# A change to a kernel

A Trainium2 kernel in raw Bass. Each change is traced through the code before it is run; then its result is given, and at the end why.

## The inputs

From the reference program:

~~~python
kernel_name = 'mk_vit_tower_postln_d1_tok_img256_r4_4946d8'
~~~

The reference program's inputs, by name, type and shape:

~~~text
x: float32 [32, 64, 64, 1]
L0_tok_p_w: float32 [3, 32]
L0_tok_p_b: float32 [32]
L0_tok_fw1: float32 [4, 32, 32, 12, 12, 2]
L0_tok_fw2: float32 [4, 32, 32, 12, 12, 2]
L0_tok_w_w: float32 [4, 32, 32]
L0_tok_w_b: float32 [4, 32]
L0_tok_bn_g: float32 [4, 32]
L0_tok_bn_b: float32 [4, 32]
L0_tok_q_w: float32 [32, 1]
L0_tok_q_b: float32 [1]
L0_attn_Wq: float32 [4, 64, 64]
L0_attn_Wk: float32 [4, 64, 64]
L0_attn_Wv: float32 [4, 64, 64]
L0_attn_Wo: float32 [4, 64, 64]
L0_attn_bo: float32 [4, 64]
L0_attn_ln1_g: float32 [4, 64]
L0_attn_ln1_b: float32 [4, 64]
L0_attn_W1: float32 [4, 64, 256]
L0_attn_b1: float32 [4, 256]
L0_attn_W2: float32 [4, 256, 64]
L0_attn_b2: float32 [4, 64]
L0_attn_ln2_g: float32 [4, 64]
L0_attn_ln2_b: float32 [4, 64]
L0_ffn_sW1: float32 [64, 64]
L0_ffn_sb1: float32 [64]
L0_ffn_sW2: float32 [64, 128]
L0_ffn_sb2: float32 [128]
L0_ffn_sW3: float32 [128, 64]
L0_ffn_sb3: float32 [64]
L0_ffn_eW1: float32 [4, 64, 128]
L0_ffn_eb1: float32 [4, 128]
L0_ffn_eW2: float32 [4, 128, 64]
L0_ffn_eb2: float32 [4, 64]
L0_ffn_eW3: float32 [4, 64, 64]
L0_ffn_eb3: float32 [4, 64]
L0_ffn_gW: float32 [64, 4]
L0_ffn_gb: float32 [4]
~~~

## The kernel

This version passes the check below. Parts that the changes do not touch are left out, as marked.

~~~python
import numpy as np
import concourse.bass as bass
from concourse import mybir
from contextlib import ExitStack
LAYERS = 4
BATCH = 32
S = 64
CH = 32
MODES = 12
Q = 32
P = 128
PAIRS = BATCH // 2
EPS = 1e-5
T_FWD_Y, T_FRONT_Y, T_FWD_X, T_INV_X, T_INV_Y, T_AVERAGE, T_FIRST, T_PICK, T_SIGN, T_ALL = \
    0, 64, 128, 640, 896, 1024, 1152, 1280, 1312, 1313
# ... lines 16 to 21 stand in the diff
    return 16 * a + 4 * quadrant + c if layout == 0 else 16 * quadrant + 4 * a + c
def last_layer_tables():
    two_pi = 2.0 * np.pi / S
    pixels = BATCH * S * S
    weigh = np.zeros((2, 2, CH, 49))
    weigh[..., 0:32] = 4.0 / pixels
    weigh[..., 31] *= 12 * 2 * 512
    weigh[..., 32:44] = 4.0 * 2.0 / (pixels * S * S)
    weigh[0, ..., 32] /= 2.0
    weigh[0, ..., 38] /= 4.0
    for part, s in ((0, 1.0), (1, -1.0)):
        weigh[0, part, :, 44] = 4.0 * 0.5 * s / (pixels * S * S)
# ... lines 34 to 46 left out
    ky = np.arange(MODES)
# ... lines 48 to 57 left out
def constants():
    two_pi = 2.0 * np.pi / S
    y = np.arange(S)
    ky = np.arange(MODES)
# ... lines 62 to 71 left out
    fwd_x = np.zeros((2, 2, 2, 2, 4, 8, 2, 2, Q))
# ... lines 73 to 93 left out
    for t in range(4):
        for par in range(2):
            inv_y[t, par, 0:6, 0, t % 2] = (weight * cy).T[par::2]
            inv_y[t, par, 0:6, 1, t % 2] = -(weight * sy).T[par::2]
    average = np.tile(np.eye(CH), (4, 4)) / 4.0
    first = np.zeros((P, P))
    first[0:CH] = 1.0
    pick = np.zeros((P, Q))
    for q in range(4):
        pick[q * Q:(q + 1) * Q, 8 * q] = 1.0
    sign = np.tile(np.repeat([1.0, -1.0], CH), 2)[:, None]
    table = np.concatenate([
        fwd_y, front_y.reshape(P, 2 * Q),
        fwd_x.reshape(4, P, P).transpose(1, 0, 2).reshape(P, 4 * P),
# ... lines 108 to 147 stand in the diff
    f32 = mybir.dt.float32
    ALU = mybir.AluOpType
    ACT = mybir.ActivationFunctionType
    X_AXIS = mybir.AxisListType.X
    L = LAYERS
    RING = 4
    KW = MODES * 2 * CH
    KYP = MODES // 2
    OCT = 4
    QUADS = 8
    UNITS = 4 * OCT
    FU = PAIRS // 2
    BLK = 16 * 2 * S
# ... lines 161 to 164 left out
    with ExitStack() as ctx:
        def sb(name, shape):
            return ctx.enter_context(nc.sbuf_tensor(name, shape, f32))
        def sem(name):
            return ctx.enter_context(nc.semaphore(name))
        V = sb("V", [P, 16 * BATCH * S])
        MZ = sb("MZ", [P, MODES * 512])
        A = sb("A", [P, 8192])
        r_ky = sb("r_ky", [P, RING * MODES * 2 * CH])
        tab = sb("tab", [P, T_ALL])
        wts = sb("wts", [P, W_PARAMS + N_PARAMS])
        lift_w = sb("lift_w", [P, CH])
# ... lines 177 to 182 left out
        fwd_x = [[tab[:, T_FWD_X + P * (2 * a + r):T_FWD_X + P * (2 * a + r + 1)] for r in range(2)] for a in range(2)]
# ... lines 184 to 190 left out
        lift = work[:, 0:P]
        conv_w = [wts[:, W_CONV + CH * l:W_CONV + CH * (l + 1)] for l in range(L)]
        w_bias, bn_gain, bn_bias = ([wts[:, W_PARAMS + L * k + l:W_PARAMS + L * k + l + 1] for l in range(L)] for k in range(3))
        q_gain, q_bias = (wts[:, W_PARAMS + 3 * L + i:W_PARAMS + 3 * L + i + 1] for i in range(2))
        Vk = V[:, :].rearrange("p (k n) -> p k n", k=16)
        Vm = V[:, :].rearrange("p (m r n) -> p m r n", m=4, r=4)
        T = [A[:, BLK * i:BLK * (i + 1)] for i in range(3)]
        Y = A[:, 6144:8192]
        G = [A[:, 2048 * i:2048 * (i + 1)] for i in range(4)]
# ... lines 200 to 209 stand in the diff
        acc, conv_2 = work[:, 241:291], work[:, 291:355]
        late = A[:, 7680:7680 + N_LATE]
        gather, last_y, last_x = late[:, 0:192], late[:, 192:320], late[:, 320:448]
        NO = 2 * MODES * BATCH
        left_over = A[:, 6144:6144 + 6 * 24]
        O = [A[:, 6144 + NO * k:6144 + NO * (k + 1)] if k < 2 else r_ky[:, NO * (k - 2):NO * (k - 1)] for k in range(KYP)]
        project, flat, half_way = MZ[:, 0:192], MZ[:, 256:512], MZ[:, 512:1536]
        def modes_of(i):
            return bank(i, 2).rearrange("p (h n) -> p h n", h=2)[:, :, 0:MODES * BATCH]
        def half_of_x(quad):
            return 4 * (1 - quad % 2) if quad < 2 else 4 * (quad % 2)
# ... lines 221 to 228 stand in the diff
        s_lspec = sem("s_lspec")
        s_min = sem("s_min")
        s_relu = sem("s_relu")
        s_T = sem("s_T")
        s_fy = sem("s_fy")
        s_Y = sem("s_Y")
# ... lines 235 to 241 stand in the diff
        s_X = sem("s_X")
        s_G = sem("s_G")
        s_half = sem("s_half")
        s_U = sem("s_U")
# ... lines 246 to 280 left out
        def at_least(eng, s, n):
            if n > 0:
                eng.wait_ge(s, n)
        block = ctx.enter_context(nc.Block())
        @block.sync
# ... lines 286 to 316 stand in the diff
                    sp.dma_start(work[:, 0:N_WORK], table[:, T_WORK:T_LATE]).then_inc(s_work, 16)
                    sp.dma_start(conv_t, weights[:, P + W_PARAMS + N_PARAMS:]).then_inc(s_work, 16)
                sp.wait_ge(s_fy, FU * l)
                for ky in range(RING, MODES):
                    load_modes(l, ky)
            sp.wait_ge(s_fx, PAIRS * (L - 1))
            sp.dma_start(late, table[:, T_LATE:T_DRAM]).then_inc(s_late, 16)
            for q in range(OCT):
                sp.wait_ge(s_ua, 2 * (q + 1))
                sp.wait_ge(s_uv, 2 * (q + 1))
# ... lines 327 to 358 stand in the diff
                nc.scalar.activation(pair, pair, ACT.Relu, bias=bias, scale=scale).then_inc(s_relu, 1)
            def squares(i):
                act.wait_ge(s_conv, i + 1)
                two = bank(6 if i < PIECES else 4 * (i % 2), 2)
                nc.scalar.activation(two, two, ACT.Square, bias=small[:, 18:19], accum_out=acc[:, i:i + 1]).then_inc(s_csq, 1)
            for l in range(L):
                if l == L - 1:
                    break
                if l:
                    act.wait_ge(s_norm, l)
                    for n in range(PAIRS):
                        relu(n)
                for q in range(OCT):
                    for r in range(4):
                        for h in range(2):
                            act.wait_ge(s_U, 2 * (UNITS * l + 4 * q + r) + h + 1)
# ... lines 375 to 391 left out
            for k in range(KYP):
                act.wait_ge(s_Z, KYP * (L - 1) + k + 1)
# ... lines 394 to 398 left out
            nc.scalar.copy(flat, bank(4)[:, 0:256]).then_inc(s_flats, 1)
            act.wait_ge(s_pbias, 1)
            for i in range(0, UNITS, 2):
# ... lines 402 to 404 left out
                if i == 2:
                    act.wait_ge(s_halfway, 1)
                    nc.scalar.copy(half_way[:, 0:512].rearrange("p (g n) -> p g n", g=2),
                                   bank(4, 2).rearrange("p (g n) -> p g n", g=2)[:, :, 0:256]).then_inc(s_halfa, 1)
                if i == 6:
                    act.wait_ge(s_lastx, 1)
                    nc.scalar.copy(spec[:, :].rearrange("p (g w y) -> p w g y", w=2, y=S)[:, 0],
                                   bank(4).rearrange("p (g y) -> p g y", y=S)).then_inc(s_spec, 1)
        @block.vector
        def _(dve):
            chain = [0]
            def link(ins):
                chain[0] += 1
# ... lines 418 to 450 stand in the diff
                    if n >= 3:
                        dve.wait_ge(s_fy, FU * (l - 1) + (n - 3) // 2 + 1)
                    nc.vector.transpose(T[n % 3].rearrange("p (k n) -> p k n", k=16), Vk[:, :, P * n:P * (n + 1)]).then_inc(s_T, 1)
                def spectra_y(u, p):
                    dve.wait_ge(s_fy, FU * (l - 1) + u + 1)
                    at_least(dve, s_fx, PAIRS * (l - 1) + 2 * u + p - 1)
                    src = bank(0, 4).rearrange("p (i s k c) -> p s c i k", i=4, s=2, k=8)[:, p]
                    nc.vector.transpose(Y[:, 1024 * p:1024 * (p + 1)].rearrange("p (c i k) -> p c i k", i=4, k=8), src).then_inc(s_Y, 1)
                def spectra_x(u):
                    dve.wait_ge(s_fx, PAIRS * (l - 1) + 2 * u + 2)
                    src = bank(4 if l == L - 1 else 4 + 2 * (u % 2), 2).rearrange("p (i n) -> p i n", i=2)[:, :, 0:MODES * CH]
                    dst = MZ[:, :].rearrange("p (k i s) -> p i k s", i=PAIRS, s=Q)[:, 2 * u:2 * u + 2]
                    nc.vector.transpose(dst, src.rearrange("p i (c k) -> p i k c", c=CH)).then_inc(s_S, 1)
# ... lines 464 to 481 left out
                for k in range(KYP):
                    dve.wait_ge(s_mix, KYP * l + k + 1)
                    src = bank(2 * (k % 4), 2).rearrange("p (h j b) -> p b h j", h=2, b=BATCH)
                    dst = MZ[:, 1024 * k:1024 * (k + 1)].rearrange("p (b h j) -> p b h j", h=2, j=16)
                    nc.vector.transpose(dst, src).then_inc(s_Z, 1)
                def spread_x(quad, r0=0, r1=4):
                    dve.wait_ge(s_X, QUADS * l + quad + 1)
                    if quad >= 4:
                        dve.wait_ge(s_U, 2 * (UNITS * l + 4 * (quad // 2 - 1)))
# ... lines 491 to 493 left out
                def moments(q, r):
                    dve.wait_ge(s_V, 2 * (UNITS * l + 4 * q + r + 1))
# ... lines 496 to 510 left out
                dve.wait_ge(s_stats, UNITS * (l + 1))
# ... lines 512 to 518 left out
                nc.vector.tensor_scalar(small[:, 9:10], bank(1)[:, 0:1], small[:, 6:7], EPS, ALU.add, ALU.add).then_inc(s_bn, 1)
# ... lines 520 to 531 left out
            nc.vector.tensor_tensor(conv_2.rearrange("p (a c) -> p a c", a=2), twice.rearrange("p (a c) -> p a c", a=2),
                                    conv_w[L - 1].unsqueeze(1).broadcast_to([P, 2, CH]), ALU.mult).then_inc(s_twice, 1)
# ... lines 534 to 546 left out
            def keep(k):
                dve.wait_ge(s_mix, KYP * l + k + 1)
                nc.vector.tensor_copy(O[k].rearrange("p (h n) -> p h n", h=2), modes_of(2 * (k % 2))).then_inc(s_Z, 1)
            def dot(k):
                dve.wait_ge(s_conv_k, k + 1)
                dve.wait_ge(s_Z, KYP * l + k + 1)
# ... lines 553 to 569 left out
            dve.wait_ge(s_dot, KYP)
            dve.wait_ge(s_osq, KYP)
# ... lines 572 to 581 left out
            nc.vector.scalar_tensor_tensor(out=small[:, 9:10], in0=small[:, 5:6], scalar=-0.25, in1=small[:, 8:9],
                                           op0=ALU.mult, op1=ALU.add).then_inc(s_bn, 1)
# ... lines 584 to 597 left out
            nc.vector.tensor_tensor(m_proj[:, :], pick, bank(1)[:, 0:1].broadcast_to([P, Q]), ALU.mult).then_inc(s_mproj, 1)
# ... lines 599 to 602 left out
            nc.vector.scalar_tensor_tensor(out=small[:, 16:17], in0=small[:, 15:16], scalar=w_bias[l], in1=small[:, 12:13],
                                           op0=ALU.mult, op1=ALU.add).then_inc(s_gain, 1)
            dve.wait_ge(s_pb, 1)
            nc.vector.tensor_scalar(small[:, 14:15], bank(2)[:, 0:1], q_bias, None, ALU.add).then_inc(s_pbias, 1)
            dve.wait_ge(s_pbias, 1)
            for i in range(1, UNITS, 2):
                dve.wait_ge(s_proj, i + 1)
                nc.vector.tensor_scalar(A[:, 512 * i:512 * (i + 1)], bank(i % 4), small[:, 14:15], None, ALU.add).then_inc(s_uv, 1)
# ... lines 611 to 614 left out
                if i == 7:
                    dve.wait_ge(s_lastx, 1)
                    nc.vector.tensor_copy(spec[:, :].rearrange("p (g w y) -> p w g y", w=2, y=S)[:, 1],
                                          bank(5).rearrange("p (g y) -> p g y", y=S)).then_inc(s_spec, 1)
# ... lines 619 to 636 stand in the diff
                    at_least(pe, s_Y, PAIRS * (l - 1) + 2 * u)
                    pe.wait_ge(s_T, PAIRS * (l - 1) + 2 * u + 2)
                    slots = (slice(0, 2), slice(0, 3, 2), slice(1, 3))[u % 3]
                    for yh in range(2):
                        for j in range(4):
                            for i in range(4):
                                rows = slice(Q * i, Q * (i + 1))
                                last = nc.tensor.matmul(bank(i)[Q * j:Q * (j + 1), :].rearrange("p (s k c) -> p s k c", s=2, k=8),
                                                        fwd_y[rows, Q * yh:Q * (yh + 1)],
                                                        T3[rows, j // 2, yh, slots, 8 * (j % 2):8 * (j % 2) + 8, :],
                                                        start=yh == 0, stop=yh == 1, tile_position=(Q * i, Q * j))
                    last.then_inc(s_fy, 1)
                def forward_x(u, p):
                    pe.wait_ge(s_Y, PAIRS * (l - 1) + 2 * u + p + 1)
# ... lines 651 to 657 left out
                def convolve(unit, quadrants, banks):
                    q, r = unit // 4, unit % 4
                    for j in range(4):
                        for n, i in enumerate(quadrants):
                            rows = slice(Q * i, Q * (i + 1))
                            last = nc.tensor.matmul(bank(banks + n)[Q * j:Q * (j + 1), :], conv_w[l][rows, :],
                                                    Vm[rows, j, r, 512 * q:512 * (q + 1)], start=True, stop=True,
                                                    tile_position=(Q * i, Q * j))
                    last.then_inc(s_conv, 1)
                def convolve_piece(i):
                    pe.wait_ge(s_relu, PAIRS * (l - 1) + 4)
                    at_least(pe, s_csq, i)
                    convolve(i // 2, (2 * (i % 2), 2 * (i % 2) + 1), 6)
                def convolve_after(n):
                    if n == 0:
                        pe.wait_ge(s_relu, PAIRS * l)
                        pe.wait_ge(s_Y, PAIRS * l)
# ... lines 675 to 681 left out
                if l:
# ... lines 683 to 691 left out
                        if l == L - 1:
                            convolve_piece(u)
                    if l == L - 1:
# ... lines 695 to 702 stand in the diff
                    pe.wait_ge(s_twice, 1)
                    if k == 0:
                        pe.wait_ge(s_csq, PIECES + AFTER)
                        pe.wait_ge(s_cbn, AFTER)
                    at_least(pe, s_dot, k - 1)
                    for par in range(2):
                        for kxh in range(2):
                            rows = slice(64 * kxh, 64 * (kxh + 1))
                            out = bank(4 + 2 * (k % 2) + kxh)[64 * par:64 * (par + 1), 0:MODES * BATCH]
                            last = nc.tensor.matmul(out.rearrange("p (x i b) -> p i x b", x=MODES, b=2), conv_2[rows, :],
                                                    spectrum(k, 2 * k + par)[rows, :, 0:2 * MODES].rearrange("p i (x b) -> p i x b", b=2),
                                                    start=True, stop=True, tile_position=(64 * kxh, 64 * par))
# ... lines 715 to 721 stand in the diff
                        pe.wait_ge(s_csq, PIECES + AFTER - 1)
                        pe.wait_ge(s_cbn, AFTER - 1)
                    if k >= turns:
                        if l == L - 1:
                            pe.wait_ge(s_osq, k - 1)
                        else:
                            pe.wait_ge(s_Z, KYP * l + k - 3)
                    for kx in range(MODES):
                        for par in range(2):
                            for kxh in range(2):
                                rows = slice(64 * kxh, 64 * (kxh + 1))
                                ky = 2 * k + par
                                src = MZ[rows, 512 * ky:512 * (ky + 1)].rearrange("p (i s) -> p i s", s=Q)[:, :, 2 * kx:2 * kx + 2]
                                out = bank(2 * (k % turns) + kxh)[64 * par:64 * (par + 1), BATCH * kx:BATCH * (kx + 1)]
                                last = nc.tensor.matmul(out.rearrange("p (i b) -> p i b", b=2),
                                                        W[ky][rows, kx, :], src, start=True, stop=True,
                                                        tile_position=(64 * kxh, 64 * par))
                    last.then_inc(s_mix, 1)
# ... lines 740 to 745 left out
                def inverse_x(quad):
                    base = half_of_x(quad)
                    for k in range(KYP):
                        if quad == 0:
                            pe.wait_ge(s_Z, KYP * l + max(k + 1, 4))
                        for par in range(2):
                            rows = slice(64 * par, 64 * (par + 1))
                            at = 512 * (base + 2 * par) + P * k
                            last = nc.tensor.matmul(ps[:, at:at + P], MZ[rows, 1024 * k + P * quad:1024 * k + P * (quad + 1)],
                                                    inv_x[layout][rows, :], start=True, stop=True, tile_position=(64 * par, 0))
# ... lines 756 to 762 stand in the diff
                                rows = slice(64 * h, 64 * (h + 1))
                                i = ((1, 3, 0, 2), (0, 2, 1, 3))[h][step]
                                x = Q * (16 * i + 4 * r)
                                at = 512 * (base + i) + 256 * quad + P * h
                                last = nc.tensor.matmul(ps[:, at:at + P], G[(2 * q + quad) % 4][rows, x:x + P], inv_y[rows, :],
                                                        start=step < 2 and quad == 0, stop=step >= 2 and quad == 1,
                                                        tile_position=(64 * h, 0))
                        return last
                    inverse_y(0)
                    inverse_y(1).then_inc(s_half, 1)
# ... lines 773 to 782 stand in the diff
                    inverse_y(3).then_inc(s_U, 1)
                inverse_x(0)
# ... lines 785 to 793 stand in the diff
                        at_least(pe, s_V, 2 * (UNITS * l + 4 * q))
                        if q == 0:
                            pe.wait_ge(s_G, (QUADS + 1) * l + 3)
                        inverse_x(2 * q + 2)
                    pe.wait_ge(s_V, 2 * (UNITS * l + 4 * q + (1 if more else 0)))
# ... lines 799 to 801 left out
                    else:
                        pe.wait_ge(s_V, 2 * (UNITS * l + 4 * q + 1))
                    unit(q, 2)
                    pe.wait_ge(s_V, 2 * (UNITS * l + 4 * q + 2))
                    if more:
                        inverse_x(2 * q + 3)
                        pe.wait_ge(s_V, 2 * (UNITS * l + 4 * q + 3))
# ... lines 809 to 861 left out
EMB = 64
# ... lines 863 to 896 left out
def mixture_layout(sW1, sb1, sW2, sb2, sW3, sb3, eW1, eb1, eW2, eb2, eW3, eb3, gW, gb):
    out = np.zeros((P, E_ALL), np.float32)
    for par in range(2):
        rows = slice(EMB * par, EMB * (par + 1))
# ... lines 901 to 910 left out
    for e in range(EXPERTS):
        out[:, E_2 + EMB * e:E_2 + EMB * (e + 1)] = eW2[e]
        out[:, E_B1 + e] = eb1[e]
        for t in range(TILES):
            at = E_B3 + EMB * (t % 8)
# ... lines 916 to 927 left out
def token_kernel(nc, tower_out, layers, mixture, table, out):
# ... lines 929 to 936 left out
    with ExitStack() as ctx:
        def sb(name, shape):
            return ctx.enter_context(nc.sbuf_tensor(name, shape, f32))
        def sem(name):
            return ctx.enter_context(nc.semaphore(name))
# ... lines 942 to 973 left out
        def bank(g, i, at=0, n=GW):
            return ps[:, 512 * (2 * g + i) + at:512 * (2 * g + i) + at + n]
# ... lines 976 to 1057 left out
        HALF = NX // 2
# ... lines 1059 to 1075 left out
        def _(sp):
            for g in range(G):
                for b2 in range(2):
                    rows = tower_out.rearrange("a (r q t b y) -> b q (a r) t y", r=4, q=GROUPS, b=2, y=S)[b2, g]
                    sp.dma_start(part(u0, g)[S * b2:S * (b2 + 1), :].rearrange("p (t y) -> p t y", y=S), rows).then_inc(s_u[g], 16)
            for l in range(1, DEPTH):
                sp.dma_start(wl[:, l, :], layers[l]).then_inc(s_wl[l], 16)
            sp.dma_start(wm[:, :], mixture).then_inc(s_wm, 16)
            for h in range(2):
                sp.wait_ge(s_nrm, h + 1)
                sp.dma_start(out[BATCH // 2 * h:BATCH // 2 * (h + 1)].rearrange("(t b) x y -> (b x) t y", b=2),
                             nrm[:, HALF * h:HALF * (h + 1)].rearrange("p (t y) -> p t y", y=S)).then_inc(s_done, 16)
            sp.wait_ge(s_done, 32)
        @block.gpsimd
        def _(pool):
            for l in range(DEPTH):
                for which in range(2):
                    pool.wait_ge(s_wl[l], 16)
                    for g in range(G):
                        pool.wait_ge(s_h0, (2 * l + which) * G + g + 1)
                        gain, bias = (wl[:, l, W_LN + 2 * which + i:W_LN + 2 * which + i + 1] for i in range(2))
                        nc.gpsimd.tensor_scalar(part(hT, g), part(h0T, g), gain, bias, ALU.mult, ALU.add).then_inc(s_h, 1)
            for g in range(G):
                pool.wait_ge(s_x, (2 * DEPTH - 2) * G + g + 1)
                nc.gpsimd.tensor_tensor(part(zb, g), part(xT, g), part(u0T, g), ALU.add).then_inc(s_zb, 1)
        @block.scalar
        def _(act):
            nc.scalar.dma_start(cst[:, :], table).then_inc(s_cst, 16)
            nc.scalar.dma_start(wl[:, 0, :], layers[0]).then_inc(s_wl[0], 16)
            for g in range(G):
                act.wait_ge(s_utr, g + 1)
                nc.scalar.copy(part(h0T, g), bank(g, 0)).then_inc(s_uraw, 1)
# ... lines 1108 to 1125 left out
            for l in range(DEPTH):
# ... lines 1127 to 1130 left out
                for g in range(G):
# ... lines 1132 to 1135 left out
                    nc.scalar.copy(part(vs, g), bank(g, 1)).then_inc(s_vs, 1)
                for g in range(G):
                    act.wait_ge(s_ktr, l * G + g + 1)
                    act.wait_ge(s_qtr, l * G + g + 1)
                    nc.scalar.copy(kqT[:, g].rearrange("p a n -> p (a n)"), bank(g, 0, 0, 2 * GW)).then_inc(s_kqT, 1)
                preload(ACT.Sqrt)
                for g in range(G):
                    act.wait_ge(s_out, l * G + g + 1)
                    nc.scalar.copy(part(oT, g), bank(g, 0)).then_inc(s_oT, 1)
# ... lines 1145 to 1171 left out
            nc.scalar.copy(coT[:, 0:P], mbank(MT, P)).then_inc(s_coT, 1)
# ... lines 1173 to 1186 left out
        def _(dve):
            chain = [0]
            def link(ins):
                chain[0] += 1
                ins.then_inc(s_link, 1)
                dve.wait_ge(s_link, chain[0])
# ... lines 1193 to 1215 left out
            def residual(l, which, done, b):
                for g in range(G):
# ... lines 1218 to 1221 left out
                    nc.vector.scalar_tensor_tensor(out=part(xT, g), in0=bank(g, b), scalar=bcol[:, 2 * l + which:2 * l + which + 1],
                                                   in1=part(zb if last_one else xT if l or which else u0T, g),
                                                   op0=ALU.add, op1=ALU.add).then_inc(s_x, 1)
            def centre_mixture():
                dve.wait_ge(s_wm, 16)
                third = [(wm[:, at:at + EMB * n].rearrange("p (n c) -> p n c", c=EMB), n) for at, n in ((E_3, 2), (E_S3, 1), (E_B3, 8))]
                for i, (w, n) in enumerate(third):
                    total = st[:, i, 0:n]
                    link(nc.vector.reduce_sum(total, w, X_AXIS))
                    nc.vector.scalar_tensor_tensor(out=w, in0=total.unsqueeze(2).broadcast_to([P, n, EMB]), scalar=-1.0 / EMB,
                                                   in1=w, op0=ALU.mult, op1=ALU.add).then_inc(s_scen, 1)
            for l in range(DEPTH):
# ... lines 1234 to 1236 left out
                for g in range(G):
# ... lines 1238 to 1241 left out
                    nc.vector.tensor_tensor(part(ks, g).rearrange("p (i n) -> p i n", n=S), k3,
                                            kmax.unsqueeze(2).broadcast_to([P, GT, S]), ALU.subtract).then_inc(s_ks, 1)
                    q3 = bank(g, 0, GW).rearrange("p (h d) -> p h d", d=DH)
                    link(nc.vector.reduce_max(hmax, q3, X_AXIS))
                    nc.vector.tensor_tensor(part(qs, g).rearrange("p (h d) -> p h d", d=DH), q3,
                                            hmax.unsqueeze(2).broadcast_to([P, GH, DH]), ALU.subtract).then_inc(s_qs, 1)
                for g in range(G):
# ... lines 1249 to 1257 left out
                    nc.vector.tensor_tensor(part(qs, g).rearrange("p (h d) -> p h d", d=DH), q3,
                                            hrec.unsqueeze(2).broadcast_to([P, GH, DH]), ALU.mult).then_inc(s_qn, 1)
# ... lines 1260 to 1321 left out
            for i in first_v:
                dve.wait_ge(s_m1, i + 1)
                dst, bias = hidden_1(i)
                nc.vector.tensor_scalar(dst, mbank(M1 + i), bias, 0.0, ALU.add, ALU.max).then_inc(s_m1v, 1)
            for half in range(2):
                for n in range(4):
                    i = 8 * half + n
                    dve.wait_ge(s_cs, 2 * half + n // 2 + 1)
                    dve.wait_ge(s_m2a, taken(second_v, i + 1)[1])
                    dst, _ = hidden_2(i)
                    nc.vector.tensor_tensor(dst, dst, mbank(MC[4 * half + n]), ALU.mult).then_inc(s_hs, 1)
                if half == 0:
                    for i in second_v:
                        dve.wait_ge(s_m2, i + 1)
                        dst, bias = hidden_2(i)
                        nc.vector.tensor_scalar(dst, mbank(M2[i]), bias, 0.0, ALU.add, ALU.max).then_inc(s_m2v, 1)
            dve.wait_ge(s_sb3, 2)
            for h in range(2):
                dve.wait_ge(s_m3, h + 1)
                nc.vector.scalar_tensor_tensor(out=zT[:, HALF * h:HALF * (h + 1)], in0=mbank(M3 + h), scalar=bcol[:, 2 * DEPTH:2 * DEPTH + 1],
                                               in1=hT[:, HALF * h:HALF * (h + 1)], op0=ALU.add, op1=ALU.add).then_inc(s_zT, 1)
            for h in range(2):
# ... lines 1344 to 1346 left out
                nc.vector.tensor_tensor(nrm[:, HALF * h:HALF * (h + 1)].rearrange("p (t e) -> p t e", e=EMB),
                                        mbank(MO + h).rearrange("p (t e) -> p t e", e=EMB),
                                        rdev[:, 8 * h:8 * (h + 1)].unsqueeze(2).broadcast_to([P, 8, EMB]), ALU.mult).then_inc(s_nrm, 1)
        @block.tensor
        def _(pe):
# ... lines 1352 to 1380 left out
            for l in range(DEPTH):
# ... lines 1382 to 1404 left out
                for g in range(G):
                    pe.wait_ge(s_kqT, l * G + g + 1)
                    pe.wait_ge(s_vs, l * G + g + 1)
                    for t in range(GP):
                        for b in range(2):
                            rows = slice(S * b, S * (b + 1))
                            last = nc.tensor.matmul(bank(g, b, P * t, P), kqT[rows, g, 0, P * t:P * (t + 1)],
                                                    part(vs, g)[rows, P * t:P * (t + 1)], start=True, stop=True,
                                                    tile_position=(S * b, 0))
# ... lines 1414 to 1469 left out
            def first_layer(i):
# ... lines 1471 to 1475 left out
                if i < 16:
                    half, e, par = i // 8, (i // 2) % 4, i % 2
# ... lines 1478 to 1496 left out
            def second_layer(i):
                half, ep, par = i // 8, (i // 2) % 2, i % 2
                freed(M2[i])
                free_after(s_m1v, s_m1a, first_v, 8 * half + 4 * ep + 2 + par + 1)
                for e2 in range(2):
                    e = 2 * ep + e2
                    src = 8 * half + 2 * e + par
# ... lines 1504 to 1506 left out
            def shared_second(i):
                half, par = (i - 4) // 2, i % 2
# ... lines 1509 to 1511 left out
                nc.tensor.matmul(mbank(M2[i]), wm[rows, E_S2:E_S2 + P], h1[rows, HALF * (16 + half):HALF * (17 + half)],
                                 start=True, stop=True, tile_position=(EMB * par, 0)).then_inc(s_m2, 1)
            def tile_of(half, par, n):
                return 8 * half + 2 * n + par
            def spread_gates(half):
                for ep in range(2):
                    for par in range(2):
                        freed(MC[4 * half + 2 * ep + par])
                    for n in range(4):
                        for par in range(2):
                            at = EMB * par + Q * half
# ... lines 1523 to 1540 left out
            for half in range(2):
# ... lines 1542 to 1544 left out
                for ep in range(2):
                    for par in range(2):
                        at = HALF * (8 * half + 2 * ep + par)
                        nc.tensor.matmul(dst[par], wm[:, E_3 + EMB * ep:E_3 + EMB * (ep + 1)], h2[:, at:at + HALF], start=ep == 0, stop=False)
                for par in range(2):
                    at = HALF * (4 + 2 * half + par)
                    nc.tensor.matmul(dst[par], wm[:, E_S3:E_S3 + EMB], h2[:, at:at + HALF], start=False, stop=False)
                rows = slice(Q * half, Q * (half + 1))
                for n in range(4):
                    for par in range(2):
                        at = E_B3 + EMB * (tile_of(half, par, n) % 8)
# ... lines 1556 to 1567 left out
_TOWER = ["p_w", "p_b", "fw1", "fw2", "w_w", "w_b", "bn_g", "bn_b", "q_w", "q_b"]
_ATTN = ["Wq", "Wk", "Wv", "Wo", "bo", "ln1_g", "ln1_b", "W1", "b1", "W2", "b2", "ln2_g", "ln2_b"]
_FFN = ["sW1", "sb1", "sW2", "sb2", "sW3", "sb3", "eW1", "eb1", "eW2", "eb2", "eW3", "eb3", "gW", "gb"]
def kernel(**inputs):
# ... lines 1572 to 1577 left out
    pixels, turned, weights, lift_rows, modes = tower_layout(_np.asarray(inputs["x"]), **given("L0_tok_", _TOWER))
    table, grid, grid_spectra = constants()
# ... lines 1580 to 1597 left out
~~~

## The check

Each version is built for the chip and then run in the instruction-level simulator with its race detector on. The run must end, and the outputs must be finite and agree with the reference within bounds. A version can fail by a data race, a semaphore race, a deadlock, NaN or inf, wrong values, a read of memory that it has not written, or a refusal by the build. The simulator fills memory that was never written with NaN and refuses most reads of bytes that still belong to an earlier tile.

## Change 1, to the kernel above

~~~diff
--- before.py
+++ after.py
@@ -16,6 +16,7 @@
 N_WORK, N_LATE = 49 + 64, 192 + 128 + 128
 T_WORK, T_LATE, T_DRAM = T_ALL, T_ALL + N_WORK, T_ALL + N_WORK + N_LATE
 W_CONV, W_PARAMS = 0, 128
+PIXEL_ROWS, SPEC_ROWS = 19, 19
 MIRROR = np.array([MODES] + list(range(1, MODES)))
 def x_of(layout, quadrant, chunk):
     a, c = chunk // 4, chunk % 4
@@ -108,40 +109,55 @@
         inv_x.reshape(2, P, P).transpose(1, 0, 2).reshape(P, 2 * P), inv_y.reshape(P, P), average, first, pick, sign,
         *last_layer_tables()], axis=1).astype(np.float32)
     line = np.linspace(0.0, 1.0, S, dtype=np.float32)
-    grid = np.zeros((3, 4, 16, BATCH, S), np.float32)
+    grid = np.zeros((4, Q, 16), np.float32)
     for i in range(4):
+        grid[i, 0:16] = np.eye(16)
         for k in range(16):
-            grid[0, i, k] = line[x_of(0, i, k)]
-    grid[1] = line
-    grid[2] = 1.0
+            grid[i, 16, k] = line[x_of(0, i, k)]
+    grid[:, 17:19] = 1.0
     lines = line.astype(np.float64)
     wave_x = np.exp(-1j * two_pi * np.outer(freq.reshape(2 * MODES), y)).reshape(2, MODES, S)
     wave_y = np.exp(-1j * two_pi * np.outer(ky, y))
     one = np.ones(S)
-    grid_spec = np.zeros((2, 2, MODES, 2, 3, MODES))
+    grid_spec = np.zeros((MODES, 3, 2, 2, Q))
     for f, (fx, fy) in enumerate(((lines, one), (one, lines), (one, one))):
-        both = np.einsum("jk,m->jkm", wave_x @ fx, wave_y @ fy)
+        both = np.einsum("jk,m->mjk", wave_x @ fx, wave_y @ fy)
         for b in range(2):
-            grid_spec[:, 0, :, b, f] = both.real
-            grid_spec[:, 1, :, b, f] = both.imag
-    spectra = np.zeros((2, 2, Q, 3 * MODES), np.float32)
-    spectra[:, :, 0:2 * MODES] = grid_spec.reshape(2, 2, 2 * MODES, 3 * MODES)
-    return table, grid.reshape(12, 16 * BATCH * S), spectra.reshape(P, 3 * MODES)
+            grid_spec[:, f, :, 0, b:2 * MODES:2] = both.real
+            grid_spec[:, f, :, 1, b:2 * MODES:2] = both.imag
+    spectra = np.zeros((4, 3, 4 * P), np.float32)
+    for k in range(4):
+        for f in range(3):
+            spectra[k, f, Q * k + 16 + f] = 1.0
+            for g in range(3):
+                spectra[k, f, P * (g + 1):P * (g + 2)] = grid_spec[4 * g + k, f].ravel()
+    return table, grid.reshape(P, 16), spectra.reshape(12, 4 * P)
 def tower_layout(x, p_w, p_b, fw1, fw2, w_w, w_b, bn_g, bn_b, q_w, q_b):
     image = x.reshape(BATCH, S, S)
     where = np.array([[x_of(0, i, k) for k in range(16)] for i in range(4)])
-    pixels = image[:, where, :].transpose(1, 2, 0, 3).reshape(4, 16 * BATCH * S)
+    pixels = np.zeros((4, Q, BATCH, S), np.float32)
+    pixels[:, 0:16] = image[:, where, :].transpose(1, 2, 0, 3)
+    pixels[:, 16:18] = 1.0
+    pixels[:, 18] = np.linspace(0.0, 1.0, S, dtype=np.float32)
+    pixels = pixels.reshape(P, BATCH * S)
     halves = image.reshape(PAIRS, 2, S, S)[:, :, where.reshape(4, 2, 8), :]
     turned = halves.transpose(1, 5, 3, 0, 2, 4).reshape(P, 2 * PAIRS * Q)
     lift = np.zeros((4, CH, 4, Q), np.float32)
-    lift[0, :, :, 0:3] = p_w.T[:, None, :]
-    lift[0, :, :, 3] = p_b[:, None]
+    lift[0, :, :, 0:16] = p_w[0][:, None, None]
+    lift[0, :, :, 16] = p_w[1][:, None]
+    lift[0, :, :, 17] = p_b[:, None]
+    lift[0, :, :, 18] = p_w[2][:, None]
     conv = np.tile(w_w.transpose(1, 0, 2).reshape(CH, LAYERS * CH), (4, 1))
     params = np.concatenate([w_b.T, bn_g.T, bn_b.T, q_w, np.broadcast_to(q_b, (CH, 1))], axis=1)
     parts = np.stack([fw1, fw2[:, :, :, MODES - MIRROR]]).transpose(1, 5, 0, 2, 4, 6, 3)
     modes = np.stack([parts, parts[..., ::-1, :]], axis=3).reshape(LAYERS * MODES, P, 2 * MODES * CH)
     weights = np.concatenate([lift.reshape(P, P), conv, np.tile(params, (4, 1)), np.tile(w_w[-1].T, (4, 4))], axis=1)
-    lift_rows = np.tile(np.concatenate([p_w.ravel(), p_b])[None], (P, 1))
+    lift_rows = np.zeros((4, Q, PAIRS, CH), np.float32)
+    for i in range(PAIRS):
+        lift_rows[:, i, i] = p_w[0]
+    for f, row in enumerate((p_w[1], p_w[2], p_b)):
+        lift_rows[:, 16 + f] = row
+    lift_rows = lift_rows.reshape(P, PAIRS * CH)
     return [np.ascontiguousarray(a) for a in (pixels, turned, weights, lift_rows, modes)]
 KEPT = {}
 def tower_kernel(nc, pixels, turned, weights, lift_rows, modes, table, grid, grid_spectra, tower_out):
@@ -200,10 +216,11 @@
         T3 = A[:, 0:6144].rearrange("p (s k b h c) -> p b h s k c", s=3, k=16, b=2, h=2)
         W = [(r_ky[:, KW * k:KW * (k + 1)] if k < RING else A[:, KW * (k - RING):KW * (k - RING + 1)])
              .rearrange("p (k n) -> p k n", n=2 * CH) for k in range(MODES)]
-        l_turned, l_grid3 = A[:, 6144:7168], [A[:, 7168 + 512 * i:7680 + 512 * i] for i in range(2)]
-        room = V[:, BLK * 15:BLK * 16]
-        l_rows, l_grid, l_spec, l_yt = room[:, 0:128], room[:, 128:128 + 3 * MODES], room[:, 192:384], room[:, 384:896]
-        l_fixed, l_term = room[:, 896:1280], room[:, 1280:1664]
+        l_turned = A[:, 6144:7168]
+        room = V[:, BLK * 13:BLK * 15]
+        l_yt, l_spec, l_rows, l_grid, l_mask = (room[:, a:b] for a, b in ((0, 1024), (1024, 1408), (1408, 1920), (1920, 2432), (2432, 2448)))
+        l_pixels = V[:, BLK * 15:BLK * 16]
+        lift_k = r_ky[:, KW * 3:KW * 3 + 16 * CH]
         def bank(i, n=1):
             return ps[:, 512 * i:512 * (i + n)]
         weigh, twice, conv_t = work[:, 0:49], work[:, 49:113], work[:, 113:241]
@@ -221,8 +238,10 @@
         def half_of_u(q, r):
             return 4 * (1 - r % 2) if q == OCT - 1 else 4 * (1 - r // 2)
         s_const = sem("s_const")
-        s_feat = [sem(f"s_feat{q}") for q in range(OCT)]
-        s_feat_last = sem("s_feat_last")
+        s_rows = sem("s_rows")
+        s_feat = sem("s_feat")
+        s_pad = sem("s_pad")
+        s_outer = sem("s_outer")
         s_zero = sem("s_zero")
         s_lift = sem("s_lift")
         s_lyt = sem("s_lyt")
@@ -235,7 +254,7 @@
         s_fx = sem("s_fx")
         s_S = sem("s_S")
         s_rload = [sem(f"s_rload{k}") for k in range(MODES)]
-        s_lift0 = sem("s_lift0")
+        s_lift_k = sem("s_lift_k")
         s_rky = sem("s_rky")
         s_mix = sem("s_mix")
         s_Z = sem("s_Z")
@@ -286,31 +305,21 @@
         def _(sp):
             sp.dma_start(l_turned, turned).then_inc(s_const, 16)
             sp.dma_start(tab[:, :], table[:, 0:T_ALL]).then_inc(s_const, 16)
+            sp.dma_start(l_grid[0:12, :], grid_spectra).then_inc(s_const, 16)
             sp.dma_start(lift, weights[:, 0:P]).then_inc(s_const, 16)
             sp.dma_start(wts[:, :], weights[:, P:P + W_PARAMS + N_PARAMS]).then_inc(s_const, 16)
-            sp.dma_start(l_rows, lift_rows).then_inc(s_const, 16)
-            sp.dma_start(l_grid, grid_spectra).then_inc(s_const, 16)
+            sp.dma_start(l_rows, lift_rows).then_inc(s_rows, 16)
             def load_modes(l, ky):
                 sp.dma_start(W[ky].rearrange("p k n -> p (k n)"), modes[l * MODES + ky]).then_inc(s_rload[ky], 16)
-            def load_features(q):
-                for f in range(4):
-                    src = (grid[4 * f - 4:4 * f, :] if f else pixels).rearrange("p (k n) -> p k n", k=16)
-                    sp.dma_start(Vk[f:P:Q, 0:15, 512 * q:512 * (q + 1)],
-                                 src[:, 0:15, 512 * q:512 * (q + 1)]).then_inc(s_feat[q], 16)
-            for ky in range(RING):
+            for ky in range(MODES):
                 load_modes(0, ky)
-            load_features(0)
-            for ky in range(RING, MODES):
-                load_modes(0, ky)
-            for q in range(1, OCT):
-                load_features(q)
-            sp.wait_ge(s_min, MODES)
-            for f in range(4):
-                src = grid[4 * f - 4:4 * f, :] if f else pixels
-                sp.dma_start(V[f:P:Q, BLK * 15:], src[:, BLK * 15:]).then_inc(s_feat_last, 16)
+            sp.dma_start(l_mask, grid).then_inc(s_rows, 16)
+            sp.dma_start(l_pixels, pixels).then_inc(s_feat, 16)
             for l in range(1, L):
                 for ky in range(RING):
                     sp.wait_ge(s_mix, KYP * (l - 1) + ky // 2 + 1)
+                    if l == 1 and ky == RING - 1:
+                        sp.wait_ge(s_U, 2 * UNITS)
                     load_modes(l, ky)
                 if l == L - 1:
                     sp.wait_ge(s_norm, l)
@@ -327,32 +336,27 @@
                 sp.dma_start(tower_out.rearrange("a (r n) -> a r n", r=4)[:, :, 512 * q:512 * (q + 1)],
                              A[0:P:8, 2048 * q:2048 * (q + 1)].rearrange("p (r n) -> p r n", r=4)).then_inc(s_out, 16)
             sp.wait_ge(s_out, 16 * OCT)
-        three = [P, PAIRS, CH]
         @block.gpsimd
         def _(pool):
             def negate(l, ky):
                 pool.wait_ge(s_rload[ky], 16 * (l + 1))
                 nc.gpsimd.tensor_scalar(W[ky][:, :, 0:CH], W[ky][:, :, 0:CH], sign, 0.0, ALU.mult, ALU.add).then_inc(s_rky, 1)
-            pool.wait_ge(s_const, 96)
-            for ky in range(RING):
+            nc.gpsimd.memset(l_yt, 0.0).then_inc(s_pad, 1)
+            pool.wait_ge(s_const, 80)
+            for ky in range(MODES):
                 negate(0, ky)
-            pool.wait_ge(s_lspec, 1)
-            for ky in range(MODES):
-                if ky % 3:
-                    at_least(pool, s_min, ky - 1)
-                    nc.gpsimd.tensor_tensor(l_grid3[ky % 2].rearrange("p (i c) -> p i c", c=CH),
-                                            l_rows[:, 0:CH].unsqueeze(1).broadcast_to(three),
-                                            l_spec[:, PAIRS * ky:PAIRS * (ky + 1)].unsqueeze(2).broadcast_to(three),
-                                            ALU.mult).then_inc(s_lift0, 1)
-                if ky >= RING:
-                    negate(0, ky)
+            pool.wait_ge(s_lyt, 2)
+            pool.wait_ge(s_rows, 32)
+            pool.wait_ge(s_mix, 2)
+            nc.gpsimd.tensor_tensor(lift_k.rearrange("p (k c) -> p k c", c=CH), lift_w[:, :].unsqueeze(1).broadcast_to([P, 16, CH]),
+                                    l_mask.unsqueeze(2).broadcast_to([P, 16, CH]), ALU.mult).then_inc(s_lift_k, 1)
             for l in range(1, L):
                 for ky in range(MODES):
                     negate(l, ky)
         @block.scalar
         def _(act):
             act.wait_ge(s_lift, 3)
-            nc.scalar.copy(l_spec, bank(1)[:, 0:MODES * PAIRS]).then_inc(s_lspec, 1)
+            nc.scalar.copy(l_spec, bank(1)[:, 0:3 * P]).then_inc(s_lspec, 1)
             scale, bias = small[:, 0:1], small[:, 1:2]
             def relu(n):
                 pair = Vk[:, :, P * n:P * (n + 1)]
@@ -418,33 +422,17 @@
                 ins.then_inc(s_chain, 1)
                 dve.wait_ge(s_chain, chain[0])
             nc.vector.memset(ps[:, :], 0.0).then_inc(s_zero, 1)
-            dve.wait_ge(s_const, 96)
-            wide = [P, MODES, CH]
-            def lift_row(f, shape):
-                return l_rows[:, CH * f:CH * (f + 1)].unsqueeze(1).broadcast_to(shape)
+            dve.wait_ge(s_const, 80)
             nc.vector.tensor_scalar(small[:, 17:18], bn_bias[L - 2], 0.0, None, ALU.max).then_inc(s_shift, 1)
-            fixed, term = (t.rearrange("p (k c) -> p k c", c=CH) for t in (l_fixed, l_term))
+            dve.wait_ge(s_lift, 1)
+            dve.wait_ge(s_pad, 1)
+            nc.vector.transpose(l_yt.rearrange("p (k i) -> p i k", i=Q)[:, 0:PAIRS, :],
+                                bank(0).rearrange("p (i x) -> p i x", x=Q)).then_inc(s_lyt, 1)
             dve.wait_ge(s_lift, 2)
-            nc.vector.transpose(l_yt.rearrange("p (k i) -> p i k", i=PAIRS),
-                                bank(0).rearrange("p (i x) -> p i x", x=Q)).then_inc(s_lyt, 1)
             nc.vector.tensor_copy(lift_w[:, :], bank(2)[:, 0:CH]).then_inc(s_lyt, 1)
-            for f in range(3):
-                link(nc.vector.tensor_tensor(term if f else fixed, lift_row(f + 1, wide),
-                                             l_grid[:, MODES * f:MODES * (f + 1)].unsqueeze(2).broadcast_to(wide), ALU.mult))
-                if f:
-                    link(nc.vector.tensor_tensor(fixed, fixed, term, ALU.add))
-            dve.wait_ge(s_lspec, 1)
-            for ky in range(MODES):
-                grid3 = l_grid3[ky % 2].rearrange("p (i c) -> p i c", c=CH)
-                if ky % 3:
-                    dve.wait_ge(s_lift0, ky - ky // 3)
-                else:
-                    link(nc.vector.tensor_tensor(grid3, lift_row(0, three),
-                                                 l_spec[:, PAIRS * ky:PAIRS * (ky + 1)].unsqueeze(2).broadcast_to(three),
-                                                 ALU.mult))
-                link(nc.vector.tensor_tensor(grid3, grid3, l_fixed[:, CH * ky:CH * (ky + 1)].unsqueeze(1).broadcast_to(three),
-                                             ALU.add))
-                nc.vector.transpose(MZ[:, 512 * ky:512 * (ky + 1)], l_grid3[ky % 2]).then_inc(s_min, 1)
+            for k in range(KYP):
+                dve.wait_ge(s_outer, k // 2 + 1)
+                nc.vector.transpose(MZ[:, 1024 * k:1024 * (k + 1)], bank((4 + 2 * k) % 8, 2)).then_inc(s_min, 1)
             for l in range(L):
                 def turn(n):
                     dve.wait_ge(s_relu, PAIRS * (l - 1) + n + 1)
@@ -619,18 +607,37 @@
         @block.tensor
         def _(pe):
             pe.wait_ge(s_zero, 1)
-            pe.wait_ge(s_const, 96)
-            nc.tensor.matmul(bank(2)[:, 0:CH], lift, conv_w[0], start=True, stop=True).then_inc(s_lift, 1)
+            pe.wait_ge(s_const, 80)
             for j in range(4):
                 b2, xh = j // 2, j % 2
                 last = nc.tensor.matmul(bank(0)[Q * j:Q * (j + 1), :], front_y[:, Q * b2:Q * (b2 + 1)],
                                         l_turned[:, 512 * xh:512 * (xh + 1)], start=True, stop=True)
             last.then_inc(s_lift, 1)
+            nc.tensor.matmul(bank(2)[:, 0:CH], lift, conv_w[0], start=True, stop=True).then_inc(s_lift, 1)
+            for g in range(3):
+                nc.tensor.matmul(bank(1)[:, P * g:P * (g + 1)], l_grid[0:12, 0:P], l_grid[0:12, P * (g + 1):P * (g + 2)],
+                                 start=g == 0, stop=False)
             pe.wait_ge(s_lyt, 1)
-            for ri in range(2):
-                last = nc.tensor.matmul(bank(1)[:, 0:MODES * PAIRS], fwd_x[0][ri],
-                                        l_yt[:, MODES * PAIRS * ri:MODES * PAIRS * (ri + 1)], start=ri == 0, stop=ri == 1)
+            for g in range(3):
+                for ri in range(2):
+                    at = Q * (MODES * ri + 4 * g)
+                    last = nc.tensor.matmul(bank(1)[:, P * g:P * (g + 1)], l_yt[:, at:at + P], fwd_x[0][ri],
+                                            start=False, stop=g == 2 and ri == 1)
             last.then_inc(s_lift, 1)
+            pe.wait_ge(s_lspec, 1)
+            pe.wait_ge(s_rows, 16)
+            for g in range(3):
+                if g == 1:
+                    pe.wait_ge(s_lyt, 2)
+                if g == 2:
+                    pe.wait_ge(s_min, 2)
+                for j in range(4):
+                    for k in range(4):
+                        rows = slice(Q * k, Q * k + SPEC_ROWS)
+                        last = nc.tensor.matmul(bank((4 + 4 * g) % 8 + k)[Q * j:Q * (j + 1), :],
+                                                l_spec[rows, P * g + Q * j:P * g + Q * (j + 1)], l_rows[rows, :],
+                                                start=True, stop=True, tile_position=(Q * k, Q * j))
+                last.then_inc(s_outer, 1)
             for l in range(L):
                 layout = l % 2
                 def forward_y(u):
@@ -695,8 +702,6 @@
                         for n in range(AFTER):
                             convolve_after(n)
                     pe.wait_ge(s_S, FU * l)
-                else:
-                    pe.wait_ge(s_lyt, 2)
                 def spectrum(k, ky):
                     return MZ[:, 512 * ky:512 * (ky + 1)].rearrange("p (i s) -> p i s", s=Q)
                 def twice_convolved(k):
@@ -715,7 +720,7 @@
                     last.then_inc(s_conv_k, 1)
                 for k in range(KYP):
                     if l == 0:
-                        pe.wait_ge(s_min, 2 * k + 2)
+                        pe.wait_ge(s_min, min(k + 3, KYP))
                     pe.wait_ge(s_rky, l * MODES + 2 * k + 2)
                     turns = 2 if l == L - 1 else 4
                     if l == L - 1 and k == 0:
@@ -756,7 +761,6 @@
                     last.then_inc(s_X, 1)
                 def unit(q, r):
                     base = half_of_u(q, r)
-                    kernel, depth = (conv_w[l], Q) if l else (lift_w, 4)
                     def inverse_y(step):
                         for quad in range(2):
                             for h in range(2):
@@ -773,10 +777,13 @@
                     for half in range(2):
                         for j in range(4):
                             for i in range(4):
-                                rows = slice(Q * i, Q * i + depth)
+                                rows = slice(Q * i, Q * i + (Q if l else PIXEL_ROWS))
                                 out = bank(base + i)[Q * j:Q * (j + 1), :].rearrange("p (s h n) -> p h s n", s=2, h=2)[:, half]
-                                src = Vm[rows, j, r, 512 * q:512 * (q + 1)].rearrange("p (s h n) -> p h s n", s=2, h=2)[:, half]
-                                nc.tensor.matmul(out, kernel[rows, :], src, start=False, stop=False,
+                                src = (Vm[rows, j, r] if l else l_pixels[rows, :])[:, 512 * q:512 * (q + 1)]
+                                chunk = 4 * j + r
+                                kernel = conv_w[l][rows, :] if l else lift_k[rows, CH * chunk:CH * (chunk + 1)]
+                                nc.tensor.matmul(out, kernel, src.rearrange("p (s h n) -> p h s n", s=2, h=2)[:, half],
+                                                 start=False, stop=False,
                                                  tile_position=(Q * i, Q * j))
                     pe.wait_ge(s_half, UNITS * l + 4 * q + r + 1)
                     inverse_y(2).then_inc(s_U, 1)
@@ -785,9 +792,9 @@
                 inverse_x(1)
                 for q in range(OCT):
                     more = q + 1 < OCT
-                    if l == 0:
-                        pe.wait_ge(s_feat[q], 64)
-                        pe.wait_ge(s_feat_last, 64)
+                    if l == 0 and q == 0:
+                        pe.wait_ge(s_feat, 16)
+                        pe.wait_ge(s_lift_k, 1)
                     pe.wait_ge(s_G, (QUADS + 1) * l + 2 * q + (3 if q else 2))
                     unit(q, 0)
                     if more:
~~~

### Trace

1. The diff, hunk by hunk.
 - Constants: `PIXEL_ROWS, SPEC_ROWS = 19, 19`.
 - Host tables: `grid` becomes [128,16], `spectra` [12,512], `pixels` [128,2048]. `lift` gets 19 live columns per quadrant, and `lift_rows` is [128,512].
 - Views: `room` is V blocks 13 and 14 and holds `l_yt`, `l_spec`, `l_rows`, `l_grid`, `l_mask`. `l_pixels` is block 15. `lift_k` is 512 columns at `KW * 3` of `r_ky`.
 - Semaphores: `s_rows`, `s_feat`, `s_pad`, `s_outer`, `s_lift_k` are added. `s_feat[q]`, `s_feat_last`, `s_lift0` go.
 - SP: new load list, and a wait on `s_U` before mode slot 3 of layer 1.
 - Pool: memset of `l_yt`, twelve `negate` calls, then `lift_k`.
 - ACT: copies 384 columns of bank 1.
 - DVE: a padded transpose into `l_yt`, then six two-bank transposes into MZ.
 - PE: bank 0 first, grid seed in bank 1, outer products over banks 4-7, 0-3, 4-7. The wait for `s_min` before the mix changes, and the `s_lyt` 2 wait moves.
 - `unit`: in layer 0 it reads `l_pixels` and `lift_k`.

2. Placement. V has 32768 columns and BLK is 2048. `room` is columns 26624 to 30720, 4096 wide, and the last view ends at 2448. The views 0-1024, 1024-1408, 1408-1920, 1920-2432, 2432-2448 are disjoint. KW is 768, so `lift_k` (512) sits inside W[3]. No allocation is added.

3. `s_const`. The DMAs that raise it are turned, table, `grid_spectra`, lift and wts: five, so 80. Pool, DVE and PE all wait for 80, the full count, so each wait needs all five. In the printed lines no wait for 96 remains.

4. Front spectra. PE writes bank 0 (`s_lift` 1), then `lift` into bank 2 (`s_lift` 2). DVE waits for `s_lift` 1 and `s_pad` 1, then writes `l_yt[p, 32k+i]` for i below 16; the Pool memset leaves i = 16..31 at zero. For g=2, ri=1, `at` = 32·20 = 640, end 768, below 1024. The output row is 32·(ky%4)+i.

5. Does the seed in bank 1 survive? g=0 has `start=True`, which clears the written bits of the whole bank. The g=1 and g=2 seeds have `start=False` and land on other columns with clear bits, so they overwrite. The `l_yt` matmuls then add where bits are set. The Trainium skill's page on PSUM states exactly this rule, and that the last flag has no effect. Seed rows are 32k+16+f, where `l_yt` gives zeros. All 384 columns are written before ACT waits for `s_lift` 3.

6. Outer product values. `l_spec[rows, P*g+Q*j…]` is [19,32] and `l_rows[rows]` is [19,512]. Rows 0..15 select pair i with `p_w[0]`; rows 16, 17, 18 carry x, y, one against `p_w[1]`, `p_w[2]`, `p_b`. The host order of f matches. The free axis of `grid_spec` is (j, real/imag, 2·kx+b), padded to 32, the old partition order. Output bank rows are (j, s) and columns (i, c); the block transpose gives (c) by (i, s), as the old MZ held.

7. Banks. g=0 writes 4-7. g=1 writes 0-3: bank 0 is released by `s_lyt` 1, bank 1 by `s_lspec` 1, bank 2 by `s_lyt` 2. g=2 writes 4-7 after `s_min` 2. DVE reads bank `(4+2k)%8`: 4, 6, 0, 2, 4, 6, with `s_outer` 1, 1, 2, 2, 3, 3. The row tiles k go to different banks, so no two row tiles share one.

8. Can the mix overwrite a bank still being transposed? Mix k=0 writes banks 0 and 1; `min(k + 3, KYP)` is 3, which covers transpose k=2. Mix 1 waits for 4 (banks 2, 3), mix 2 for 5 (banks 4, 5), mix 3 for 6 (banks 6, 7). Mix 4 also waits for `s_Z` 1. These waits suffice.

9. `lift_k` against W[3]. Pool waits for `s_mix` 2, so the mix over ky 2 and 3 has finished reading. PE waits for `s_lift_k` 1 before `unit(0, 0)`. SP reloads slot 3 only after `s_U` reaches 64, when all 32 units of layer 0 are done. Pool reads `lift_w` behind `s_lyt` 2 and `l_mask` behind `s_rows` 32. All operands are in SBUF.

10. Does V get overwritten under its readers? Unit (q, r) output goes to chunks 4j+r. Chunk 15 is written only for r=3, at columns 512q, after unit (q,3) has read them; later units read higher columns. Chunks 13 and 14 are touched only after unit (0,1), past `s_lift_k` and all the front reads. In values, chunk k takes pixel row k by the identity, row 16 gives the x line, row 17 `p_b`, row 18 the y line. These agree.

11. `s_rows`. SP issues `sp.dma_start(l_rows, lift_rows).then_inc(s_rows, 16)`, then twelve mode loads, then `sp.dma_start(l_mask, grid).then_inc(s_rows, 16)`. No wait stands between the two. Pool waits for 32, the full total. PE executes `pe.wait_ge(s_rows, 16)` and then reads `l_rows`. Is 16 reached only by the `l_rows` load?

12. Both loads are in flight together on one semaphore. The Trainium skill's DMA page says that completion is not FIFO per issuing engine, that each DMA's 16 comes as separate engine increments, and that a shared semaphore can reach a value through a later DMA's increments while the earlier data is missing. So `l_mask` (64 bytes per partition) may supply all or part of the 16. Nothing PE has waited for before (`s_zero`, `s_const` 80, `s_lyt` 1, `s_lspec` 1) implies that `l_rows` landed: it is not among the five `s_const` loads. Nor does anything hold back `l_mask` until PE has passed. The twelve mode loads between them use their own semaphores and only delay `l_mask`. The question stays open in the code: different increments can meet this wait.

13. Other new semaphores. `s_feat` has one DMA and a wait of 16. `s_pad` and `s_lift_k` have one increment each. `s_outer` and `s_min` are each raised by one engine in order. `s_rload[ky]` for layer 1 follows the layer 0 mix, which needs `s_rky`, so its earlier count was consumed. No wait cycle appears: PE needs `s_min` 2, which needs only `s_outer` 1.

14. Weighing. Values, banks, lifetimes and order close everywhere except at `s_rows`. The partial wait for 16 out of 32 is a structural fault independent of timing, and a race detector that looks at which increments may satisfy a wait should report it. The unordered read of `l_rows` is its consequence. A pass remains possible if the detector treats DMAs of one queue as completing in order. The forecast is a semaphore race on `s_rows`.

Verdict before the run: it fails with a semaphore race (chance of passing: 23 in 100).

### Result

The version failed with a semaphore race.

~~~text
SemaphoreRace: PE (I-1530) waits for semaphore $101 s_rows >= 16, which can be met by SP (I-57) (incremented it to 16) and also by SP (I-70) (incremented it to 32): on hardware the wait may pass after either.
~~~

## Trying a fix

Steps 11 and 12 found this: the PE wait for `s_rows` 16 can be met by SP I-57, the `l_rows` load counted to 16, or by I-70, the `l_mask` load counted to 32. `l_mask` needs its own semaphore, so that neither count depends on the other.

~~~diff
--- before.py
+++ after.py
@@ -240,4 +240,5 @@
         s_const = sem("s_const")
         s_rows = sem("s_rows")
+        s_mask = sem("s_mask")
         s_feat = sem("s_feat")
         s_pad = sem("s_pad")
@@ -314,5 +315,5 @@
             for ky in range(MODES):
                 load_modes(0, ky)
-            sp.dma_start(l_mask, grid).then_inc(s_rows, 16)
+            sp.dma_start(l_mask, grid).then_inc(s_mask, 16)
             sp.dma_start(l_pixels, pixels).then_inc(s_feat, 16)
             for l in range(1, L):
@@ -347,5 +348,5 @@
                 negate(0, ky)
             pool.wait_ge(s_lyt, 2)
-            pool.wait_ge(s_rows, 32)
+            pool.wait_ge(s_mask, 16)
             pool.wait_ge(s_mix, 2)
             nc.gpsimd.tensor_tensor(lift_k.rearrange("p (k c) -> p k c", c=CH), lift_w[:, :].unsqueeze(1).broadcast_to([P, 16, CH]),
~~~

Each semaphore now has one DMA and a wait for its full 16. PE needs only `l_rows` and Pool needs only `l_mask`, so both data edges remain. One more semaphore brings the count back to that of the passing kernel, since the change removed six and added five. The remaining risk is a fault in the new front or its numbers that the race report hid; the traced lifetimes and banks make that less likely. Chance of passing: 84 in 100.

The patched version passed the check.

The run confirms that with the mask load counted on `s_mask` the check reports no race and that no hidden fault followed; the patched version was not run on a chip. The patch cures the fault and keeps the change, at the price of one semaphore. Raising PE's wait to `s_rows` 32 would also give a full count, but would hold the outer products for the mask load; that was not tried.

## Why change 1 failed

What decides the case is that a DMA's increments identify that DMA only when no other load in flight can supply the counted value. Before the change, `l_rows` was one of six loads on `s_const`, and Pool, DVE and PE each waited for all 96, so no wait had to tell one load from another.

The Trainium skill's DMA page says that each engine posts its own +1 and that two DMAs in flight on one semaphore can fill each other's count. PE could then read stale bytes. One engine would have to run ahead through its share of twelve mode loads, so this is permitted but probably rare on a chip (not run).

The trace in hindsight. The forecast of the failure was right; steps 11 and 12 decided it. One step is false in its numbers. Step 9 says "only after `s_U` reaches 64, when all 32 units of layer 0 are done"; `UNITS = 4 * OCT` is 16, so `2 * UNITS` is 32 and layer 0 has 16 units. Its conclusion holds with the right values. Step 12 goes too far where it lets `l_mask` supply all of the 16: both loads span 128 partitions and so use all 16 engines, and on each engine the increment of `l_mask` lands after that of `l_rows`, so it can supply only a part. Step 10 rested partly on left-out lines, since the writers of V in layer 0 are not printed. The result settles the question left open in step 12 and the doubt in step 14 about one queue's DMAs: the checker does not take their order as given. The patched version passed, so the check found no second fault behind the first.

To carry over. When a change adds a second DMA to a semaphore that already has one, compare every wait with the full total of increments that can be in flight. A wait for the first 16 of 32 does not prove that the first load has landed unless the increments of the second are ordered after that wait, or after all the increments of the first.
